# A change to a kernel

A Trainium2 kernel in raw Bass. Each change is traced through the code before it is run; then its result is given, and at the end why.

## The inputs

From the reference program:

~~~python
kernel_name = 'mk_gnn_resnorm_d4_gnn_r16_e3bad9'
~~~

The reference program's inputs, by name, type and shape:

~~~text
x: float32 [3125, 256]
src: int32 [100000]
dst: int32 [100000]
edge_type_8: int32 [100000]
edge_weight: float32 [100000]
edge_weight_n2: float32 [100000]
L0_gnn_gamma: float32 [256]
L0_gnn_beta: float32 [256]
L0_gnn_W_in: float32 [256, 256]
L0_gnn_b_in: float32 [256]
L0_gnn_W_out: float32 [256, 256]
L0_gnn_b_out: float32 [256]
L0_gnn_W_x2i: float32 [512, 512]
L0_gnn_b_x2i: float32 [512]
L0_gnn_W_h2h: float32 [256, 512]
L1_gnn_basis: float32 [4, 256, 256]
L1_gnn_w_comp: float32 [8, 4]
L1_gnn_bias: float32 [256]
L2_gnn_W: float32 [256, 256]
L2_gnn_b_lin: float32 [256]
L2_gnn_att: float32 [4, 128]
L2_gnn_b_conv: float32 [256]
L3_gnn_weight: float32 [8, 256, 256]
L3_gnn_bias: float32 [256]
~~~

## The kernel

This version passes the check below. Parts that the changes do not touch are left out, as marked.

~~~python
from contextlib import ExitStack
import numpy as np
import concourse.bass as bass
from concourse import mybir
F32 = mybir.dt.float32
BF16 = mybir.dt.bfloat16
I32 = mybir.dt.int32
I16 = mybir.dt.int16
ALU = mybir.AluOpType
ACT = mybir.ActivationFunctionType
AX = mybir.AxisListType
P = 128
N = 3125
E = 100000
D = 256
R = 8
NB = 4
H = 4
DH = D // H
T = -(-N // P)
# ... lines 21 to 26 stand in the diff
EC = -(-E // (P * BODY)) * BODY
EH = EC // 2
PAIRS = -(-E // (2 * P)) + T
CH = -(-2 * PAIRS // BODY) * BODY
CHP = -(-(P * EC + BUCKETS * (2 * P - 1)) // (2 * P)) * 2 + GRP
LOOPS = CH // BODY
EPS = 1e-5
MAXN = 1.0 - 0.004
LARGEST = float(np.float32(1.0 - 1e-7))
STEP = 2.0 ** 100
class Count:
    def __init__(self, eng, sem):
        self.eng, self.sem, self.n, self.base, self.k = eng, sem, 0, None, 0
    def step(self, ins):
        ins.then_inc(self.sem, 1)
        if self.base is None:
            self.n += 1
        else:
            self.k += 1
    def value(self):
        return self.n if self.base is None else self.base + self.k
    def wait(self, but=0):
        self.eng.wait_ge(self.sem, self.value() - but)
    def enter(self, i, per):
        assert self.base is None or self.k == self.per, (self.k, self.per)
        self.base, self.k, self.per = i * per + self.n, 0, per
    def leave(self, count):
        assert self.k == self.per, (self.k, self.per)
        self.n, self.base = self.n + count * self.per, None
class Mem:
# ... lines 57 to 63 left out
    def sb(self, name, shape, dt=F32):
        return self.ctx.enter_context(self.nc.sbuf_tensor(f"{self.tag}_{name}", shape, dt))
    def ps(self, name, shape, dt=F32):
        return self.ctx.enter_context(self.nc.psum_tensor(f"{self.tag}_{name}", shape, dt))
    def sem(self, name):
        self.sems.append(self.nc.alloc_semaphore(f"{self.tag}_{name}"))
        return self.sems[-1]
class Shared:
    pass
def make_constants(nc, g):
    with ExitStack() as ctx:
        m = Mem(nc, ctx, "const")
        made = m.sem("made")
        nums = m.sb("nums", [P, CHP], I32)
        pair_nums = m.sb("pair_nums", [P, CHP // 2], I32)
        block = ctx.enter_context(nc.Block())
        @block.gpsimd
        def _(pool):
# ... lines 82 to 88 stand in the diff
            nc.gpsimd.tensor_copy(g.iota[:], nums[:])
            nc.gpsimd.tensor_copy(g.pair_start[:], pair_nums[:])
            nc.gpsimd.tensor_copy(g.iota_b[:], nums[:, 0:P])
            nc.gpsimd.affine_select(out=g.ident[:], in_=g.ident[:], compare_op=ALU.not_equal, fill=1.0,
# ... lines 93 to 100 stand in the diff
    with ExitStack() as ctx:
        m = Mem(nc, ctx, "sort")
        e_end = [m.sb("e_dst", [P, EC], I32), m.sb("e_src", [P, EC], I32)]
        e_type = m.sb("e_type", [P, EC], I32)
        e_w = [m.sb("e_w_in", [P, EC]), m.sb("e_w_out", [P, EC])]
        empty = g.tmp.rearrange("p t d -> p (t d)")[:, 0:CHP * 4].rearrange("p (c w) -> p c w", w=4)
# ... lines 107 to 132 stand in the diff
        tick = m.sem("tick")
        landed = [m.sem(f"landed_{r}") for r in range(RING)]
        rec_in = m.sem("rec_in")
        gamma, beta, mean, rstd, var, tmp = (m.sb(n, [P, D]) for n in ("gamma", "beta", "mean", "rstd", "var", "tmp"))
        ones_last = m.sb("ones_last", [P, P])
        p_mean = m.ps("p_mean", [P, 2, 512])
        x_in, masked, summed, squared, h_ready, h_out = (m.sem(n) for n in (
            "x_in", "masked", "summed", "squared", "h_ready", "h_out"))
# ... lines 141 to 143 left out
        rest = E - full * EC
        steps = EC // BODY
        @block.sync
        def _(sp):
            sp.wait_ge(filled, 1)
            for tile, arr in ((e_end[0], dst), (e_end[1], src), (e_type, etype), (e_w[0], w_in), (e_w[1], w_out)):
                sp.dma_start(tile[0:full, :], arr[0:full * EC].rearrange("(p c) -> p c", c=EC)).then_inc(edges_in, 16)
                sp.dma_start(tile[full:P, 0:rest], arr[full * EC:E].rearrange("(p c) -> p c", p=1)).then_inc(edges_in, 16)
# ... lines 152 to 157 left out
            sp.dma_start(g.x[0:LAST, T - 1, :], a["x"][(T - 1) * P:N, :]).then_inc(x_in, 16)
# ... lines 159 to 162 left out
            for k in range(2):
                for r in range(RING):
                    sp.wait_ge(landed[r], 16 * GRP * steps * (k + 1))
                sp.dma_start(g.rec[k][:].rearrange("p c w -> p (c w)"),
# ... lines 167 to 170 left out
        def _(dve):
            nc.vector.memset(e_end[0][:], NP)
            nc.vector.memset(e_end[1][:], NP)
            nc.vector.memset(e_type[:], 0)
            nc.vector.memset(e_w[0][:], 0.0)
            nc.vector.memset(e_w[1][:], 0.0).then_inc(filled, 1)
            c = Count(dve, vec_step)
            nc.vector.memset(g.x[:, T - 1, :], 0.0)
            c.step(nc.vector.memset(empty, 0.0))
            c.wait()
            nc.vector.memset(empty[:, :, 2], -1.0).then_inc(filled, 1)
            nc.vector.memset(zeros[:], 0.0)
# ... lines 183 to 234 stand in the diff
            v = Vector(nc, dve, c, roots)
            dve.wait_ge(summed, 1)
            v.ts(mean[:], p_mean[:, 0, 0:D], 1.0 / N, ALU.mult)
            v.tt(g.h, g.x[:], over_tiles(mean[:]), ALU.subtract)
            dve.wait_ge(emptied, 32)
            nc.vector.tensor_tensor(g.tmp, g.h, g.h, ALU.mult).then_inc(squared, 1)
            dve.wait_ge(summed, 2)
            v.ts(var[:], p_mean[:, 1, 0:D], 1.0 / N, ALU.mult, EPS, ALU.add)
            v.sqrt(rstd[:], var[:], tmp[:])
            v.recip(rstd[:], rstd[:])
            v.tt(rstd[:], rstd[:], gamma[:], ALU.mult)
            v.tt(g.h, g.h, over_tiles(rstd[:]), ALU.mult)
            v.tt(g.h, g.h, over_tiles(beta[:]), ALU.add)
# ... lines 248 to 262 stand in the diff
                last = nc.tensor.matmul(p_mean[:, 0, 0:D], g.ones_f[:], g.x[:, t, :], start=t == 0, stop=t == T - 1)
            last.then_inc(summed, 1)
            pe.wait_ge(masked, 2)
            pe.wait_ge(squared, 1)
            for t in range(T):
                last = nc.tensor.matmul(p_mean[:, 1, 0:D], ones_last[:] if t == T - 1 else g.ones_f[:],
                                        g.tmp[:, t, :], start=t == 0, stop=t == T - 1)
            last.then_inc(summed, 1)
        @block.scalar
        def _(act):
            def stage(k, at, r):
                s = slice(r * GRP, (r + 1) * GRP)
                nc.scalar.copy(ring_place[:, s], place[k][:, bass.ds(at, GRP)])
                nc.scalar.copy(ring_rec[:, s, :], records[k][:, bass.ds(at, GRP), :]).then_inc(staged, 1)
            for k in range(2):
                act.wait_ge(placed, k + 1)
                if k:
                    roots.root(act, rstd[:], var[:])
                for r in range(RING):
                    if k:
                        act.wait_ge(landed[r], 16 * GRP * steps)
                    stage(k, r * GRP, r)
                with act.Fori(1, steps) as i:
                    for r in range(RING):
                        act.wait_ge(landed[r], i * (16 * GRP) + 16 * GRP * steps * k)
# ... lines 288 to 293 stand in the diff
                                    base=LAST, pattern=[[0, P]], channel_multiplier=-1).then_inc(masked, 1)
            pool.wait_ge(emptied, 32)
            for k in range(2):
                with pool.Fori(0, steps) as i:
                    for r in range(RING):
                        pool.wait_ge(staged, i * RING + (r + 1 + RING * steps * k))
                        pool.sem_inc(tick, 1)
                        for j in range(r * GRP, (r + 1) * GRP):
                            pool.indirect_dma_start(rec_dram[k].ap(), bass.IndirectOffsetOnAxis(
                                ap=ring_place[:, j:j + 1], axis=0), ring_rec[:, j, :], None).then_inc(landed[r], 16)
def aggregate(nc, g, tag, k, table, words, word, acc, weighted, ones_column):
    width = words + ones_column
    with ExitStack() as ctx:
        m = Mem(nc, ctx, tag)
        rows = m.sb("rows", [P, BODY, width])
        hot = m.sb("hot", [P, BODY, P])
        ring_row = m.sb("ring_row", [P, BODY], I32)
        sums = m.ps("sums", [P, 2 * RING, 512])
        ready = m.sem("ready")
        staged = m.sem("staged")
        tick = m.sem("tick")
        hot_ready = m.sem("hot_ready")
        summed = m.sem("summed")
        psum_free = m.sem("psum_free")
        added = m.sem("added")
        landed = [m.sem(f"landed_{r}") for r in range(RING)]
        block = ctx.enter_context(nc.Block())
        @block.scalar
        def _(act):
            def stage(at, r):
                nc.scalar.copy(ring_row[:, r * GRP:(r + 1) * GRP],
                               g.rec[k][:, bass.ds(at, GRP), word]).then_inc(staged, 1)
            for r in range(RING):
                stage(r * GRP, r)
            with act.Fori(1, LOOPS) as i:
# ... lines 329 to 332 left out
        def _(pool):
            if ones_column:
                nc.gpsimd.memset(rows[:, :, words:width], 1.0).then_inc(ready, 1)
            with pool.Fori(0, LOOPS) as i:
                for r in range(RING):
                    pool.wait_ge(staged, i * RING + (r + 1))
                    pool.sem_inc(tick, 1)
                    for j in range(r * GRP, (r + 1) * GRP):
                        pool.indirect_dma_start(rows[:, j, 0:words], None, table, bass.IndirectOffsetOnAxis(
                            ap=ring_row[:, j:j + 1], axis=0)).then_inc(landed[r], 16)
        @block.tensor
        def _(pe):
            if ones_column:
                pe.wait_ge(ready, 1)
            with pe.Fori(0, LOOPS) as i:
                for r in range(RING):
                    pe.wait_ge(landed[r], i * (16 * GRP) + 16 * GRP)
                    pe.wait_ge(hot_ready, i * RING + (r + 1))
                    pe.wait_ge(psum_free, i * RING + (r + 1))
                    for q in range(GRP):
                        j = r * GRP + q
                        last = nc.tensor.matmul(sums[:, 2 * r + q // 2, 0:width], hot[:, j, :], rows[:, j, :],
                                                start=q % 2 == 0, stop=q % 2 == 1)
                    last.then_inc(summed, 1)
        @block.vector
        def _(dve):
            def build(at, r):
                for q in range(GRP):
                    last = nc.vector.tensor_scalar(
                        hot[:, r * GRP + q, :], g.iota[:, 0:P], g.rec[k][:, bass.ds(at + q, 1), 2],
                        g.rec[k][:, bass.ds(at + q, 1), 3] if weighted else None,
                        ALU.is_equal, ALU.mult if weighted else ALU.bypass)
                last.then_inc(hot_ready, 1)
            dve.sem_inc(psum_free, RING)
            build(0, 0)
            with dve.Fori(0, LOOPS) as i:
                tiles = tiles_of(nc, mybir.EngineType.DVE, g.pair_tile[k], i * (BODY // 2), BODY // 2)
                for r in range(RING):
                    build(i * BODY + (r + 1) * GRP, (r + 1) % RING)
                    dve.wait_ge(summed, i * RING + (r + 1))
                    for q in range(2):
# ... lines 374 to 376 left out
                        last = nc.vector.tensor_tensor(at, sums[:, 2 * r + q, 0:width], at, ALU.add)
                        last.then_inc(added, 1)
                    dve.wait_ge(added, i * (2 * RING) + (2 * r + 2))
                    dve.sem_inc(psum_free, 1)
class Vector:
    def __init__(self, nc, dve, count, roots=None):
        self.nc, self.dve, self.c, self.roots, self.asked = nc, dve, count, roots, 0
    def did(self, ins):
        self.c.step(ins)
        self.c.wait()
# ... lines 387 to 396 left out
    def sqrt(self, out, x, tmp):
        self.asked += 1
        self.dve.sem_inc(self.roots.asked, 1)
# ... lines 400 to 409 left out
class Roots:
    def __init__(self, nc, m):
        self.nc, self.asked, self.given, self.k = nc, m.sem("root_asked"), m.sem("root_given"), 0
# ... lines 413 to 419 left out
        self.mean, self.var, self.tmp, self.root = (m.sb(n, [P, T]) for n in ("ln_mean", "ln_var", "ln_tmp", "ln_root"))
# ... lines 421 to 441 left out
def normalise(nc, g, ln, dve, c, v):
    stats, mean, var, tmp = ln.stats, ln.mean, ln.var, ln.tmp
# ... lines 444 to 448 left out
    c.wait()
# ... lines 450 to 460 left out
def gated_update(nc, g, a):
    with ExitStack() as ctx:
# ... lines 463 to 476 left out
        tmp = m.sb("tmp", [P, D])
# ... lines 478 to 481 left out
        cleared, loaded, product, copied, staged, turn, back, gates, acted, vec, done = (m.sem(n) for n in (
# ... lines 483 to 497 left out
        def _(pe):
            pe.wait_ge(loaded, 144)
            for n in range(2):
                for i in range(2):
                    if n + i:
                        pe.wait_ge(copied, 2 * n + i)
                    for s in range(2):
                        last = nc.tensor.matmul(p_w[:], w_first[:, n, s, i * P:(i + 1) * P], w_x[:, 2 * n + s, :],
                                                start=s == 0, stop=s == 1)
                    last.then_inc(product, 1)
# ... lines 508 to 522 left out
            def step(t, b):
                transposes(t + 1, 1 - b)
                products(t, b)
# ... lines 526 to 529 left out
        def _(act):
            act.sem_inc(acted, 2)
            def stage(t, b):
                nc.scalar.copy(tile[:, b, 0, :], g.acc[:, bass.ds(t, 1), 0:D].rearrange("p t d -> p (t d)")).then_inc(staged, 1)
                nc.scalar.copy(tile[:, b, 1, :], g.acc2[:, bass.ds(t, 1), 0:D].rearrange("p t d -> p (t d)")).then_inc(staged, 1)
# ... lines 535 to 542 left out
            def step(t, b):
                back_of(t + 1, 1 - b)
                stage(t + 2, b)
                tanhs(t, b)
# ... lines 547 to 555 left out
        def _(dve):
# ... lines 557 to 564 left out
            dve.sem_inc(done, 2)
# ... lines 566 to 570 left out
            def stage(t, b):
                nc.vector.tensor_copy(side[:, b, :], sides[:, bass.ds(t, 1), :].rearrange("p t d -> p (t d)")).then_inc(staged, 1)
                nc.vector.tensor_copy(tile[:, b, 2, :], g.h[:, bass.ds(t, 1), :].rearrange("p t d -> p (t d)")).then_inc(staged, 1)
# ... lines 574 to 577 left out
            def update(t, b):
# ... lines 579 to 586 left out
                dve.sem_inc(done, 1)
            def step(t, b):
                back_of(t + 1, 1 - b)
                stage(t + 2, b)
                update(t, b)
# ... lines 592 to 600 left out
def relation_tables(nc, g, a, tag, t_dram, relational):
    parts = 2 if relational else 1
    with ExitStack() as ctx:
# ... lines 604 to 614 left out
        loaded, made, staged, turn, back, mixing, unmixed, product, low_out, high_out = (m.sem(n) for n in (
            "loaded", "made", "staged", "turn", "back", "mixing", "unmixed", "product", "low_out", "high_out"))
        stored = [m.sem(f"stored_{q}") for q in range(2)]
# ... lines 618 to 620 left out
        def _(sp):
# ... lines 622 to 625 left out
            else:
                sp.dma_start(w[:, 0, :, :], a["L1_gnn_basis"].rearrange("b i o -> (b i) o")
                             .rearrange("(r p) o -> p r o", p=P)).then_inc(loaded, 16)
                for n in range(P // R):
                    sp.dma_start(comp[n * R:(n + 1) * R, :], a["L1_gnn_w_comp"]).then_inc(loaded, 16)
# ... lines 631 to 642 left out
        def _(pool):
            if not relational:
                pool.wait_ge(loaded, loads)
                for s in range(2):
                    nc.gpsimd.tensor_copy(mix[:, s, :].rearrange("p (j b) -> p j b", b=NB),
                                          comp[:].unsqueeze(1).broadcast_to([P, P // NB, NB])).then_inc(made, 1)
                pool.wait_ge(made, 2)
                for s in range(2):
                    v = mix[:, s, :].rearrange("p (j b) -> p j b", b=NB)
                    nc.gpsimd.affine_select(out=v, in_=v, compare_op=ALU.is_ge, fill=0.0, base=P * s,
                                            pattern=[[-R, P // NB], [0, NB]], channel_multiplier=1).then_inc(made, 1)
                pool.wait_ge(made, 4)
                for s in range(2):
                    v = mix[:, s, :].rearrange("p (j b) -> p j b", b=NB)
                    nc.gpsimd.affine_select(out=v, in_=v, compare_op=ALU.is_ge, fill=0.0, base=R - 1 - P * s,
                                            pattern=[[R, P // NB], [0, NB]], channel_multiplier=-1).then_inc(made, 1)
        @block.tensor
        def _(pe):
            pe.wait_ge(loaded, loads)
            if not relational:
                pe.wait_ge(made, 6)
            with pe.Fori(0, T) as t:
                pe.wait_ge(staged, t + 1)
                for s in range(2):
                    last = nc.tensor.transpose(p_t[:, s, :], tile[:, s * P:(s + 1) * P], g.ident[:])
                last.then_inc(turn, 1)
                pe.wait_ge(back, t + 1)
                if not relational:
                    for s in range(2):
                        last = nc.tensor.matmul(p_m[:], mix[:, s, :], turned[:, s, :], start=s == 0, stop=s == 1)
                    last.then_inc(mixing, 1)
# ... lines 674 to 676 left out
                for q in range(4):
                    for s in range(parts):
                        last = nc.tensor.matmul(p_o[:, q, :, :], turned[:, s, :] if relational else mixed[:],
                                                w[:, s, 2 * q:2 * q + 2, :], start=s == 0, stop=s == parts - 1)
                    if q % 2:
                        last.then_inc(product, 1)
        @block.scalar
        def _(act):
            act.sem_inc(low_out, 1)
# ... lines 686 to 700 left out
        def _(dve):
            dve.sem_inc(high_out, 1)
# ... lines 703 to 723 left out
def relu_update(nc, g, tag, bias_ap, after=None, out=None):
    with ExitStack() as ctx:
        m = Mem(nc, ctx, tag)
        bias = m.sb("bias", [P, D])
        loaded, vec, ready, stored = m.sem("loaded"), m.sem("vec"), m.sem("ready"), m.sem("stored")
# ... lines 729 to 734 left out
        def _(sp):
            sp.dma_start(bias[:], row_of_all(bias_ap)).then_inc(loaded, 16)
            if out is not None:
# ... lines 738 to 740 left out
                sp.dma_start(out[(T - 1) * P:N, :], g.x[0:LAST, T - 1, :]).then_inc(stored, 16)
                sp.wait_ge(stored, 32)
        @block.vector
        def _(dve):
# ... lines 745 to 752 left out
            dve.sem_inc(ready, 1)
def hyperbolic_prepare(nc, g, a, lx_dram, msg_dram, sj_dram):
    with ExitStack() as ctx:
# ... lines 756 to 763 left out
        loaded, staged, turn, back, product, copied, vec, logs, lx_out, lx_in, scored, tables, thrown, tanhs, lns = (
            m.sem(n) for n in ("loaded", "staged", "turn", "back", "product", "copied", "vec", "logs", "lx_out",
                               "lx_in", "scored", "tables", "thrown", "tanhs", "lns"))
        logs_of = {n: m.sem(f"log_of_{n}") for n in "xur"}
# ... lines 768 to 771 left out
        y, tmp = g.y, g.tmp
# ... lines 773 to 795 left out
        def _(pe):
            pe.wait_ge(loaded, 48)
            with pe.Fori(0, T) as t:
                pe.wait_ge(staged, t + 1)
                for q in range(2):
                    last = nc.tensor.transpose(p_t[:, q, :], tile[:, q * P:(q + 1) * P], g.ident[:])
# ... lines 802 to 804 left out
                for q in range(2):
                    last = nc.tensor.matmul(p_w[:, 0:D], turned[:, q, :], w[:, q, :], start=q == 0, stop=q == 1)
                last.then_inc(product, 1)
        @block.scalar
        def _(act):
            act.sem_inc(copied, 1)
            with act.Fori(0, T) as t:
# ... lines 812 to 814 left out
                nc.scalar.copy(y[:, bass.ds(t, 1), :].rearrange("p t d -> p (t d)"), p_w[:, 0:D]).then_inc(copied, 1)
# ... lines 816 to 828 left out
        def _(dve):
# ... lines 830 to 839 left out
            def arctanh_over(out, n, which, t1, t2, t3, turn_no):
# ... lines 841 to 846 left out
                dve.sem_inc(logs_of[which], 1)
# ... lines 848 to 877 left out
            dve.sem_inc(logs_of["u"], 1)
# ... lines 879 to 922 left out
            dve.sem_inc(logs, 1)
# ... lines 924 to 930 left out
            dve.sem_inc(scored, 1)
def neighbour_max(nc, g, sj_dram):
    PER = GRP * H
    with ExitStack() as ctx:
# ... lines 935 to 941 left out
        tmp = m.sb("tmp", [P, T, H])
        rest = m.sb("rest", [P, (T + 1) * 2 * H])
        p_t = m.ps("p_t", [P, 2, H, P])
        staged, tick, taken, vec, copied, turn, reduced, placed, away_ready = (m.sem(n) for n in (
            "staged", "tick", "taken", "vec", "copied", "turn", "reduced", "placed", "away_ready"))
        landed = [m.sem(f"landed_{r}") for r in range(RING)]
# ... lines 948 to 950 left out
        def _(act):
            def stage(at, r):
                nc.scalar.copy(ring_row[:, r * GRP:(r + 1) * GRP],
                               g.rec[0][:, bass.ds(at, GRP), 0]).then_inc(staged, 1)
            act.wait_ge(placed, 1)
            def distance(at, r):
                for q in range(GRP):
                    last = nc.scalar.activation(away[:, r * GRP + q, :], g.iota[:, 0:P], ACT.Abs, scale=STEP,
                                                bias=minus_local[:, bass.ds(at + q, 1)])
                last.then_inc(away_ready, 1)
# ... lines 961 to 969 left out
            act.sem_inc(turn, 1)
            with act.Fori(0, T) as t:
                act.wait_ge(turn, t + 1)
                nc.scalar.copy(four[:].rearrange("p h n -> p (h n)"),
                               low[:, bass.ds(t, 1), :, :].rearrange("p t h n -> p (t h n)")).then_inc(copied, 1)
        @block.gpsimd
        def _(pool):
            with pool.Fori(0, LOOPS) as i:
                for r in range(RING):
                    pool.wait_ge(staged, i * RING + (r + 1))
                    pool.sem_inc(tick, 1)
# ... lines 981 to 984 left out
        def _(pe):
            with pe.Fori(0, T) as t:
                pe.wait_ge(copied, t + 1)
                pe.wait_ge(reduced, t + 1)
                for h in range(H):
                    last = nc.tensor.transpose(p_t[:, 0, h, :], four[:, h, :], g.ident[:])
                last.then_inc(turn, 1)
        @block.vector
        def _(dve):
            c = Count(dve, vec)
            v = Vector(nc, dve, c)
            nc.vector.tensor_scalar(minus_local[:], g.rec[0][:, :, 2], -STEP, None, ALU.mult).then_inc(placed, 1)
            v.did(nc.vector.memset(g.big[:, 0:(T + 1) * H * P], STEP))
            t = Count(dve, taken)
            def turn_of(i):
                t.enter(i, RING * PER)
                tiles = tiles_of(nc, mybir.EngineType.DVE, g.pair_tile[0], i * (BODY // 2), BODY // 2)
                for r in range(RING):
                    dve.wait_ge(away_ready, i * RING + (r + 1))
                    dve.wait_ge(landed[r], i * (16 * GRP) + 16 * GRP)
                    for q in range(GRP):
                        for h in range(H):
                            if not (isinstance(i, int) and i + r + q == 0):
                                t.wait(H - 1)
# ... lines 1009 to 1016 left out
            t.wait()
            dve.sem_inc(reduced, 1)
# ... lines 1019 to 1037 left out
def attend(nc, g, msg_dram):
    W = D + H
    PARTS = 3 * 2 * H
    with ExitStack() as ctx:
# ... lines 1042 to 1045 left out
        hot = m.sb("hot", [P, BODY, P])
        hot_t = m.sb("hot_t", [P, 2, GRP, P], BF16)
        seen = m.sb("seen", [P, GRP, 2 * H])
# ... lines 1049 to 1054 left out
        (staged, tick, hot_ready, widened, turn, back, looked, alphas, exps, ready, summed, added, vec, psum_free) = (
            m.sem(n) for n in ("staged", "tick", "hot_ready", "widened", "turn", "back", "looked", "alphas", "exps", "ready",
                               "summed", "added", "vec", "psum_free"))
        landed = [m.sem(f"landed_{r}") for r in range(RING)]
        block = ctx.enter_context(nc.Block())
        @block.gpsimd
        def _(pool):
            with pool.Fori(0, LOOPS) as i:
                for r in range(RING):
                    pool.wait_ge(staged, i * RING + (r + 1))
                    pool.sem_inc(tick, 1)
# ... lines 1066 to 1069 left out
        def _(act):
            def stage(at, r):
                nc.scalar.copy(ring_row[:, r * GRP:(r + 1) * GRP],
                               g.rec[0][:, bass.ds(at, GRP), 0]).then_inc(staged, 1)
# ... lines 1074 to 1078 left out
            def widen(i, r):
                act.wait_ge(hot_ready, i * RING + (r + 1))
                s = slice((r % RING) * GRP, (r % RING + 1) * GRP)
                nc.scalar.copy(hot[:, s, :], hot_b[:, s, :]).then_inc(widened, 1)
# ... lines 1083 to 1100 left out
        def _(pe):
            def turn_over(i, r):
                pe.wait_ge(hot_ready, i * RING + (r + 1))
                for q in range(GRP):
                    last = nc.tensor.transpose(p_t[:, r % 2, q, :], hot_b[:, (r % RING) * GRP + q, :], g.ident_b[:])
                last.then_inc(turn, 1)
            def look(i, r, tiles):
                pe.wait_ge(back, i * RING + (r + 1))
                for q in range(GRP):
                    last = nc.tensor.matmul(p_s[:, r % 2, PARTS * q:PARTS * (q + 1)], hot_t[:, r % 2, q, :],
                                            g.sm3[:, bass.ds(tiles[q // 2], 1), :].rearrange("p t s -> p (t s)"),
                                            start=True, stop=True)
                last.then_inc(looked, 1)
            def turn_of(i, last_turn=False):
                tiles = tiles_of(nc, mybir.EngineType.PE, g.pair_tile[0], i * (BODY // 2) + 2, BODY // 2)
                for r in range(RING):
# ... lines 1117 to 1124 left out
                    for q in range(GRP):
                        last = nc.tensor.matmul(sums[:, 2 * (r % 2) + q // 2, 0:W], hot[:, r * GRP + q, :],
                                                weighted[:, r * GRP + q, :], start=q % 2 == 0, stop=q % 2 == 1)
                    last.then_inc(summed, 1)
# ... lines 1129 to 1135 left out
        def _(dve):
            c = Count(dve, vec)
            v = Vector(nc, dve, c)
            def one_hot(i, r, q):
                made = nc.vector.tensor_scalar(hot_b[:, (r % RING) * GRP + q, :], g.iota_b[:],
                                               g.rec[0][:, bass.ds(i * BODY + (r * GRP + q), 1), 2], None,
                                               ALU.is_equal)
                if q == GRP - 1:
                    made.then_inc(hot_ready, 1)
# ... lines 1145 to 1147 left out
            def add(i, r, tiles):
# ... lines 1149 to 1155 left out
                dve.sem_inc(psum_free, 1)
            def scores(i, r, one_hot=None):
# ... lines 1158 to 1161 left out
                def then(ins, q=None):
# ... lines 1163 to 1165 left out
                    c.wait()
# ... lines 1167 to 1173 left out
                dve.sem_inc(alphas, 1)
            def turn_of(i, first=False, last_turn=False):
# ... lines 1176 to 1181 left out
                for r in range(RING):
                    dve.wait_ge(exps, i * RING + (r + 1))
                    for q in range(r * GRP, (r + 1) * GRP):
                        last = nc.vector.tensor_tensor(
# ... lines 1186 to 1188 left out
                    last.then_inc(ready, 1)
# ... lines 1190 to 1192 left out
                    if not (first and r == 0):
                        before = tiles[2 * r:2 * r + 2]
                        add(i, r - 1, before) if r else add(i - 1, RING - 1, before)
            dve.sem_inc(psum_free, 2)
# ... lines 1197 to 1207 left out
def hyperbolic_finish(nc, g, a, msg_dram, o_dram):
    W = D + H
    with ExitStack() as ctx:
# ... lines 1211 to 1214 left out
        total = m.sb("total", [P, T, H])
        square, norm, scale, t1 = (m.sb(n, [P, T]) for n in ("square", "norm", "scale", "t1"))
        roots, ln = Roots(nc, m), NormTiles(m)
        loaded, alphas, exps, vec, divided, out_stored, out_in, norms, tanhs = (m.sem(n) for n in (
            "loaded", "alphas", "exps", "vec", "divided", "out_stored", "out_in", "norms", "tanhs"))
        block = ctx.enter_context(nc.Block())
        y, tmp = g.y, g.tmp
        flat = o_dram.ap().rearrange("n (q d) -> (n q) d", d=DH)
        @block.sync
        def _(sp):
# ... lines 1225 to 1227 left out
            for h in range(H):
                sp.dma_start(flat[h * N:h * N + (T - 1) * P, :].rearrange("(t p) d -> p t d", p=P),
                             y[:, 0:T - 1, h * DH:(h + 1) * DH]).then_inc(out_stored, 16)
                sp.dma_start(flat[h * N + (T - 1) * P:(h + 1) * N, :],
# ... lines 1232 to 1235 left out
            sp.dma_start(y[0:LAST, T - 1, :], o_dram.ap()[(T - 1) * P:N, :]).then_inc(out_in, 16)
# ... lines 1237 to 1245 left out
        def _(dve):
# ... lines 1247 to 1251 left out
            v.tt(own[:], own[:], g.sm[:, 0:T, H:2 * H], ALU.subtract)
            dve.sem_inc(alphas, 1)
            dve.wait_ge(exps, 1)
            dve.wait_ge(loaded, 32)
            v.tt(total[:], g.acc[:, 0:T, D:W], own[:], ALU.add)
            v.ts(total[:], total[:], 1e-15, ALU.max)
            v.recip(total[:], total[:])
            for h in range(H):
                cols = slice(h * DH, (h + 1) * DH)
                v.tt(y[:, :, cols], y[:, :, cols], over_features(own[:, :, h], DH), ALU.mult)
                v.tt(y[:, :, cols], y[:, :, cols], g.acc[:, 0:T, cols], ALU.add)
                v.tt(y[:, :, cols], y[:, :, cols], over_features(total[:, :, h], DH), ALU.mult)
            dve.sem_inc(divided, 1)
# ... lines 1265 to 1271 left out
            dve.sem_inc(norms, 1)
# ... lines 1273 to 1281 left out
def build(nc, a, out):
    dram = lambda name, shape: nc.dram_tensor(name, shape, F32)
    h_dram = dram("batch_normed", (NP, D))
    t_dram = [dram(f"relation_rows_{n}", (NP * R, D)) for n in range(2)]
    lx_dram, o_dram = dram("log_rows", (NP, D)), dram("attended", (NP, D))
    msg_dram, sj_dram = dram("messages", (NP, D + H)), dram("scores", (NP, H))
    with ExitStack() as ctx:
        m = Mem(nc, ctx, "g")
        g = Shared()
        g.iota = m.sb("iota", [P, CHP])
        g.pair_start = m.sb("pair_start", [P, CHP // 2])
# ... lines 1293 to 1299 stand in the diff
        g.pair_tile = [m.sb(f"pair_tile_{k}", [P, CHP // 2], I32) for k in range(2)]
        make_constants(nc, g)
        g.x = m.sb("x", [P, T, D])
        g.acc = m.sb("acc", [P, T + 1, D + H])
        g.si, g.sj = m.sb("si", [P, T, H]), m.sb("sj", [P, T, H])
        g.sm = m.sb("sm", [P, T + 1, 2 * H])
        g.sm3 = m.sb("sm3", [P, T + 1, 3 * 2 * H], BF16)
        g.big = m.sb("big", [P, (T + 1) * H * P])
        g.h = g.big[:, 0:T * D].rearrange("p (t d) -> p t d", d=D)
        g.acc2 = g.big[:, T * D:T * D + (T + 1) * (D + 1)].rearrange("p (t d) -> p t d", d=D + 1)
        g.y = g.h
        g.tmp = g.big[:, T * D:2 * T * D].rearrange("p (t d) -> p t d", d=D)
# ... lines 1312 to 1327 left out
def clear(nc, parts):
    with ExitStack() as ctx:
        block = ctx.enter_context(nc.Block())
        @block.vector
        def _(dve):
            for part in parts:
                nc.vector.memset(part, 0.0)
_TURNED = {"L0_gnn_W_in": "L0_gnn_W_in_T", "L0_gnn_W_out": "L0_gnn_W_out_T", "L2_gnn_W": "L2_gnn_W_T"}
def kernel(**inputs):
# ... lines 1337 to 1348 left out
    out = nc.dram_tensor("out_0", (N, D), F32, kind="ExternalOutput").ap()
    build(nc, args, out)
    return _run(nc, [arrays], core_ids=[0]).results[0]["out_0"]
~~~

## The check

Each version is built for the chip and then run in the instruction-level simulator with its race detector on. The run must end, and the outputs must be finite and agree with the reference within bounds. A version can fail by a data race, a semaphore race, a deadlock, NaN or inf, wrong values, a read of memory that it has not written, or a refusal by the build. The simulator fills memory that was never written with NaN and refuses most reads of bytes that still belong to an earlier tile.

## Change 1, to the kernel above

~~~diff
--- before.py
+++ after.py
@@ -21,6 +21,7 @@
 NP = T * P
 LAST = N - (T - 1) * P
 BUCKETS = T + 1
+B32 = 32
 GRP = 4
 RING = 4
 BODY = GRP * RING
@@ -82,7 +83,7 @@
             nc.gpsimd.iota(nums[:], [[1, CHP]], base=0, channel_multiplier=0).then_inc(made, 1)
             nc.gpsimd.iota(pair_nums[:], [[2 * P, CHP // 2]], base=0, channel_multiplier=0).then_inc(made, 1)
             nc.gpsimd.memset(g.ident[:], 0.0).then_inc(made, 1)
-            nc.gpsimd.memset(g.minus_upto[:], -1.0).then_inc(made, 1)
+            nc.gpsimd.memset(g.earlier[:], 1.0).then_inc(made, 1)
             nc.gpsimd.memset(g.ones_b[:], 1.0)
             nc.gpsimd.memset(g.ones_f[:], 1.0)
             pool.wait_ge(made, 4)
@@ -93,8 +94,8 @@
                                     base=0, pattern=[[-1, P]], channel_multiplier=1).then_inc(made, 1)
             pool.wait_ge(made, 5)
             nc.gpsimd.tensor_copy(g.ident_b[:], g.ident[:])
-            nc.gpsimd.affine_select(out=g.minus_upto[:], in_=g.minus_upto[:], compare_op=ALU.is_ge, fill=0.0,
-                                    base=0, pattern=[[-1, P]], channel_multiplier=1)
+            nc.gpsimd.affine_select(out=g.earlier[:], in_=g.earlier[:], compare_op=ALU.is_gt, fill=0.0,
+                                    base=0, pattern=[[1, P]], channel_multiplier=-1)
 def sort_edges(nc, g, a, h_dram):
     src, dst, etype, w_in, w_out = (a[n] for n in ("src", "dst", "edge_type_8", "edge_weight", "edge_weight_n2"))
     rec_dram = [nc.dram_tensor(f"records_by_{k}", (P * CHP, 4), F32) for k in ("dst", "src")]
@@ -107,26 +108,42 @@
         records = [g.acc[:].rearrange("p t d -> p (t d)")[:, k * EC * 4:(k + 1) * EC * 4]
                    .rearrange("p (c w) -> p c w", w=4) for k in range(2)]
         place = [m.sb(f"place_{k}", [P, EC], I32) for k in range(2)]
-        tile_no = m.sb("tile_no", [P, EC], I32)
-        local = m.sb("local", [P, EC], I32)
-        hot = m.sb("hot", [P, EC], BF16)
-        zeros = m.sb("zeros", [P, EH])
-        running = m.sb("running", [P, EC])
-        rank = m.sb("rank", [P, EC])
-        pos = m.sb("pos", [P, EC])
-        pos_i = m.sb("pos_i", [P, EC], I32)
-        base = m.sb("base", [P, 1])
-        end_i = m.sb("end_i", [P, 2], I32)
-        tile_count = m.sb("tile_count", [P, CHP // 2])
+        early = g.rec[1][:].rearrange("p c w -> p (c w)")
+        tile_no, local = early[:, 0:EC].bitcast(I32), early[:, EC:2 * EC].bitcast(I32)
+        running, rest_of = early[0:B32, 2 * EC:3 * EC], early[0:B32, 3 * EC:4 * EC]
+        tile_b = m.sb("tile_b", [P, EC], BF16)
+        in_h = (T * D * 2) // EC
+        hots_h = g.big[:, 0:T * D].bitcast(BF16)[:, 0:in_h * EC].rearrange("p (b c) -> p b c", c=EC)
+        hots_own = m.sb("hots", [P, BUCKETS - in_h, EC], BF16)
+        hot_of = [hots_h[:, b, :] if b < in_h else hots_own[:, b - in_h, :] for b in range(BUCKETS)]
+        row_of = m.sb("row_of", [P, 2 * B32 - 1], BF16)
+        pick = m.sb("pick", [3 * B32, BUCKETS, P], BF16)
+        below = m.sb("below", [B32, B32])
+        zeros = m.sb("zeros", [B32, EH])
+        middle = m.sb("middle", [B32, EC], BF16)
+        parts = m.sb("parts", [3 * B32, EC], BF16)
+        sizes = m.sb("sizes", [B32, 3])
+        sizes_i = m.sb("sizes_i", [B32, 2], I32)
+        passed = m.sb("passed", [B32, CHP // 2], BF16)
+        spare = g.tmp.rearrange("p t d -> p (t d)")[:, CHP * 4:CHP * 4 + 3 * EC]
+        rank, pos = spare[:, 0:EC], spare[:, EC:2 * EC]
+        pos_i = spare[:, 2 * EC:3 * EC].bitcast(I32)
         ring_rec = m.sb("ring_rec", [P, BODY, 4])
         ring_place = m.sb("ring_place", [P, BODY], I32)
-        before = m.ps("before", [P, 2, 512])
+        ranks = m.ps("ranks", [P, 2, 2, 512])
         total = m.ps("total", [P, 2, 512])
         filled = m.sem("filled")
         edges_in = m.sem("edges_in")
         emptied = m.sem("emptied")
         hot_ready = m.sem("hot_ready")
+        totaled = m.sem("totaled")
+        sized = m.sem("sized")
+        based = m.sem("based")
+        split = m.sem("split")
+        tiled = m.sem("tiled")
         ranked = m.sem("ranked")
+        picked = m.sem("picked")
+        masks = m.sem("masks")
         vec_step = m.sem("vec_step")
         placed = m.sem("placed")
         staged = m.sem("staged")
@@ -183,52 +200,75 @@
             dve.wait_ge(edges_in, 160)
             for k in range(2):
                 key, other, rec = e_end[k], e_end[1 - k], records[k]
-                nc.vector.memset(tile_count[:], 0.0)
-                nc.vector.memset(base[:], 0.0)
-                nc.vector.memset(pos[:], 0.0)
-                nc.vector.tensor_scalar(tile_no[:], key[:], 7, None, ALU.arith_shift_right)
-                nc.vector.tensor_scalar(local[:], key[:], P - 1, None, ALU.bitwise_and)
+                c.step(nc.vector.tensor_scalar(tile_no, key[:], 7, None, ALU.arith_shift_right))
+                nc.vector.tensor_scalar(local, key[:], P - 1, None, ALU.bitwise_and)
                 nc.vector.tensor_scalar(rec[:, :, 0], other[:], float(N - 1), None, ALU.min)
                 nc.vector.tensor_copy(rec[:, :, 3], e_w[k][:])
-                c.step(nc.vector.scalar_tensor_tensor(rank[:], other[:], float(R), e_type[:], ALU.mult, ALU.add))
+                c.step(nc.vector.scalar_tensor_tensor(rank, other[:], float(R), e_type[:], ALU.mult, ALU.add))
                 c.wait()
-                nc.vector.tensor_copy(rec[:, :, 2], local[:])
-                c.step(nc.vector.tensor_scalar(rec[:, :, 1], rank[:], float(N * R - 1), None, ALU.min))
+                c.step(nc.vector.tensor_copy(tile_b[:], tile_no))
+                nc.vector.tensor_copy(rec[:, :, 2], local)
+                c.step(nc.vector.tensor_scalar(rec[:, :, 1], rank, float(N * R - 1), None, ALU.min))
                 c.wait()
-                with dve.Fori(0, BUCKETS) as b:
-                    c.enter(b, 8)
-                    nc.vector.tensor_scalar(hot[:], tile_no[:], g.iota[:, bass.ds(b, 1)], None,
+                if k:
+                    dve.wait_ge(ranked, BUCKETS * k)
+                for b in range(BUCKETS):
+                    nc.vector.tensor_scalar(hot_of[b], tile_b[:], float(b), None,
                                             ALU.is_equal).then_inc(hot_ready, 1)
-                    dve.wait_ge(ranked, b + (1 + BUCKETS * k))
-                    for h in range(2):
-                        c.step(nc.vector.tensor_tensor_scan(
-                            running[:, h * EH:(h + 1) * EH], total[:, h, 0:EH], zeros[:],
-                            base[:] if h == 0 else running[:, EH - 1:EH], ALU.add, ALU.max))
-                        c.wait()
-                    c.step(nc.vector.tensor_tensor(rank[:].rearrange("p (h c) -> p h c", h=2),
-                                                   running[:].rearrange("p (h c) -> p h c", h=2),
-                                                   before[:, :, 0:EH], ALU.add))
-                    c.step(nc.vector.tensor_scalar(end_i[:, 0:1], running[:, EC - 1:EC], float(2 * P - 1), None,
-                                                   ALU.add))
+                dve.wait_ge(totaled, k + 1)
+                for h in range(2):
+                    c.step(nc.vector.tensor_tensor_scan(
+                        running[:, h * EH:(h + 1) * EH], total[0:B32, h, 0:EH], zeros[:],
+                        0.0 if h == 0 else running[:, EH - 1:EH], ALU.add, ALU.max))
                     c.wait()
-                    c.step(nc.vector.tensor_scalar(end_i[:, 1:2], end_i[:, 0:1], 8, 8, ALU.arith_shift_right,
-                                                   ALU.arith_shift_left))
+                c.step(nc.vector.tensor_scalar(sizes_i[:, 0:1], running[:, EC - 1:EC], float(2 * P - 1), None, ALU.add))
+                c.wait()
+                c.step(nc.vector.tensor_scalar(sizes_i[:, 1:2], sizes_i[:, 0:1], 8, 8, ALU.arith_shift_right,
+                                               ALU.arith_shift_left))
+                c.wait()
+                c.step(nc.vector.tensor_copy(sizes[:, 0:1], sizes_i[:, 1:2]))
+                c.wait()
+                dve.sem_inc(sized, 1)
+                dve.wait_ge(based, k + 1)
+                c.step(nc.vector.tensor_copy(sizes[:, 1:2], ranks[0:B32, 0, 0, 0:1]))
+                c.wait()
+                c.step(nc.vector.tensor_tensor(sizes[:, 2:3], sizes[:, 0:1], sizes[:, 1:2], ALU.add))
+                for h in range(2):
+                    cols = slice(h * EH, (h + 1) * EH)
+                    c.step(nc.vector.scalar_tensor_tensor(running[:, cols], running[:, cols], sizes[:, 1:2],
+                                                          total[0:B32, h, 0:EH], ALU.add, ALU.subtract))
+                c.wait()
+                c.step(nc.vector.tensor_scalar(passed[:], g.pair_start[0:B32, :], sizes[:, 2:3], None, ALU.is_ge))
+                c.step(nc.vector.tensor_copy(parts[0:B32, :], running))
+                c.wait()
+                c.step(nc.vector.tensor_tensor(rest_of, running, parts[0:B32, :], ALU.subtract))
+                c.wait()
+                c.step(nc.vector.tensor_copy(middle[:], rest_of))
+                c.wait()
+                nc.vector.tensor_copy(parts[B32:2 * B32, :], middle[:])
+                c.step(nc.vector.tensor_tensor(rest_of, rest_of, middle[:], ALU.subtract))
+                c.wait()
+                nc.vector.tensor_copy(parts[2 * B32:3 * B32, :], rest_of).then_inc(split, 1)
+                dve.wait_ge(tiled, k + 1)
+                nc.vector.tensor_scalar(g.pair_tile[k][:], ranks[:, 1, 1, 0:CHP // 2], float(T), None,
+                                        ALU.min).then_inc(picked, 1)
+                if k == 0:
+                    c.step(nc.vector.memset(pos, 0.0))
                     c.wait()
-                    nc.vector.tensor_copy(base[:], end_i[:, 1:2])
-                    c.step(nc.vector.copy_predicated(pos[:], hot[:].bitcast(I16), rank[:]))
-                    c.wait()
-                    c.step(nc.vector.scalar_tensor_tensor(tile_count[:], g.pair_start[:], base[:], tile_count[:],
-                                                          ALU.is_ge, ALU.add))
-                    c.wait()
-                    c.step(nc.vector.tensor_copy(end_i[:, 0:1], end_i[:, 1:2]))
-                c.leave(BUCKETS)
-                nc.vector.tensor_scalar(g.pair_tile[k][:], tile_count[:], float(T), None, ALU.min)
-                c.step(nc.vector.tensor_copy(pos_i[:], pos[:]))
+                for b in range(BUCKETS):
+                    dve.wait_ge(ranked, BUCKETS * k + b + 1)
+                    if b:
+                        dve.wait_ge(picked, (BUCKETS + 1) * k + b + 1)
+                    nc.vector.copy_predicated(pos.rearrange("p (h c) -> p h c", h=2),
+                                              hot_of[b].bitcast(I16).rearrange("p (h c) -> p h c", h=2),
+                                              ranks[:, b % 2, :, 0:EH]).then_inc(picked, 1)
+                dve.wait_ge(picked, (BUCKETS + 1) * (k + 1))
+                c.step(nc.vector.tensor_copy(pos_i, pos))
                 c.wait()
-                nc.vector.tensor_scalar(tile_no[:], pos_i[:], 7, None, ALU.arith_shift_right)
-                c.step(nc.vector.tensor_scalar(local[:], pos_i[:], P - 1, None, ALU.bitwise_and))
+                nc.vector.tensor_scalar(tile_no, pos_i, 7, None, ALU.arith_shift_right)
+                c.step(nc.vector.tensor_scalar(local, pos_i, P - 1, None, ALU.bitwise_and))
                 c.wait()
-                c.step(nc.vector.scalar_tensor_tensor(place[k][:], local[:], float(CHP), tile_no[:], ALU.mult,
+                c.step(nc.vector.scalar_tensor_tensor(place[k][:], local, float(CHP), tile_no, ALU.mult,
                                                       ALU.add))
                 c.wait()
                 dve.sem_inc(placed, 1)
@@ -248,15 +288,28 @@
             dve.sem_inc(h_ready, 1)
         @block.tensor
         def _(pe):
+            pe.wait_ge(masks, 8)
             for k in range(2):
-                with pe.Fori(0, BUCKETS) as b:
-                    pe.wait_ge(hot_ready, b + (1 + BUCKETS * k))
+                for b in range(BUCKETS):
+                    pe.wait_ge(hot_ready, BUCKETS * k + b + 1)
                     for h in range(2):
-                        nc.tensor.matmul(before[:, h, 0:EH], g.minus_upto[:], hot[:, h * EH:(h + 1) * EH],
-                                         start=True, stop=True)
+                        last = nc.tensor.matmul(total[0:B32, h, 0:EH], row_of[:, B32 - 1 - b:2 * B32 - 1 - b],
+                                                hot_of[b][:, h * EH:(h + 1) * EH], start=b == 0, stop=b == BUCKETS - 1)
+                last.then_inc(totaled, 1)
+                pe.wait_ge(sized, k + 1)
+                nc.tensor.matmul(ranks[0:B32, 0, 0, 0:1], below[:], sizes[:, 0:1],
+                                 start=True, stop=True).then_inc(based, 1)
+                pe.wait_ge(split, k + 1)
+                nc.tensor.matmul(ranks[:, 1, 1, 0:CHP // 2], g.ones_b[0:B32, :], passed[:],
+                                 start=True, stop=True).then_inc(tiled, 1)
+                for b in range(BUCKETS):
+                    pe.wait_ge(picked, (BUCKETS + 1) * k + b)
                     for h in range(2):
-                        last = nc.tensor.matmul(total[:, h, 0:EH], g.ones_b[:], hot[:, h * EH:(h + 1) * EH],
-                                                start=True, stop=True)
+                        cols = slice(h * EH, (h + 1) * EH)
+                        nc.tensor.matmul(ranks[:, b % 2, h, 0:EH], g.earlier[:], hot_of[b][:, cols],
+                                         start=True, stop=False)
+                        last = nc.tensor.matmul(ranks[:, b % 2, h, 0:EH], pick[:, b, :], parts[:, cols],
+                                                start=False, stop=True)
                     last.then_inc(ranked, 1)
             pe.wait_ge(x_in, 64)
             for t in range(T):
@@ -288,6 +341,19 @@
                         stage(k, i * BODY + r * GRP, r)
         @block.gpsimd
         def _(pool):
+            nc.gpsimd.memset(row_of[:], 0.0).then_inc(masks, 1)
+            nc.gpsimd.memset(pick[:], 0.0).then_inc(masks, 1)
+            nc.gpsimd.memset(below[:], 1.0).then_inc(masks, 1)
+            pool.wait_ge(masks, 3)
+            nc.gpsimd.memset(row_of[:, B32 - 1:B32], 1.0).then_inc(masks, 1)
+            for n in range(3):
+                pool.wait_ge(masks, 4 + n)
+                nc.gpsimd.affine_select(out=pick[n * B32:(n + 1) * B32, :, :], in_=pick[n * B32:(n + 1) * B32, :, :],
+                                        compare_op=ALU.not_equal, fill=1.0, base=0,
+                                        pattern=[[1, BUCKETS], [0, P]], channel_multiplier=-1).then_inc(masks, 1)
+            pool.wait_ge(masks, 7)
+            nc.gpsimd.affine_select(out=below[:], in_=below[:], compare_op=ALU.is_gt, fill=0.0,
+                                    base=0, pattern=[[1, B32]], channel_multiplier=-1).then_inc(masks, 1)
             nc.gpsimd.memset(ones_last[:], 1.0).then_inc(masked, 1)
             pool.wait_ge(masked, 1)
             nc.gpsimd.affine_select(out=ones_last[:], in_=ones_last[:], compare_op=ALU.is_gt, fill=0.0,
@@ -1293,7 +1359,7 @@
         g.ident = m.sb("ident", [P, P])
         g.ident_b = m.sb("ident_b", [P, P], BF16)
         g.iota_b = m.sb("iota_b", [P, P], BF16)
-        g.minus_upto = m.sb("minus_upto", [P, P], BF16)
+        g.earlier = m.sb("earlier", [P, P], BF16)
         g.ones_b = m.sb("ones_b", [P, P], BF16)
         g.ones_f = m.sb("ones_f", [P, P])
         g.rec = [m.sb(f"rec_{k}", [P, CHP, 4]) for k in range(2)]
~~~

### Trace

1. The hunks, in order.
 - `B32 = 32` is added.
 - Constants: `g.minus_upto` becomes `g.earlier`, a memset of 1.0 and a strict select.
 - `sort_edges` storage: scratch moves into `g.rec[1]` (`early`) and `g.big` (`hots_h`, `spare`). New tiles are `tile_b`, `hots`, `pick`, `row_of`, `below`, `parts`, `middle`, `sizes`, `sizes_i`, `passed`. PSUM `before` (2 banks) becomes `ranks` (4 banks). Seven semaphores are added.
 - DVE: the `Fori` over buckets becomes an unrolled one-hot pass, one scan over 32 rows, a three-way bf16 split and 26 predicated copies.
 - PE: column sums into `total[0:B32]`, a base matmul, a tile count, then double-buffered ranks.
 - Pool: masks are built, counted by `masks`. `build` renames one tile.

2. Numbers: T=25, BUCKETS=26, EC=784, EH=392, CHP=840, CHP//2=420. `full`=127 and `rest`=432.

3. Constants. `made` reaches 4 through two iotas and the memsets of `ident` and `earlier`, so `wait_ge(made, 4)` precedes both selects. `earlier[p, f]` keeps 1 where f-p>0. As lhsT it counts lower partitions in the same column. The old form gave the inclusive sum minus the count of p>=m, which is the same number once the column's own total is removed.

4. Do the aliases fit? `early` needs 4*784=3136 of 3360 floats. `in_h`=12800//784=16, so `hots_h` takes 12544 of 12800 bf16 and `hots_own` holds 10 buckets. `spare` starts at 3360 in `g.tmp` and ends at 5712, under 6400, clear of `empty` (0 to 3360). All fit, and `hot_of` has exactly 26 entries.

5. Who else touches those bytes? `g.rec[1]` is loaded by sp for k=1 only after `landed` reaches the second total. Those scatters follow `staged`, which follows `placed`=2, which follows the last `place[1]` computation. `g.h` is first written by DVE after `wait_ge(summed, 1)`. PE raises `summed` after its rank matmuls, and DVE's own copies were waited with `picked`. `g.tmp` is rewritten by DVE after `emptied`, past the last `pos_i` read. These reuses are ordered.

6. Space in bytes. The printed global tiles add to about 146,096. The sort tiles add to 15,680 (edges) + 6,272 (`place`) + about 29,722 (new scratch) + 320 + 6,144 + 512 = about 58,650. The total of about 204,750 stands against roughly 212,992 usable, leaving about 8 KB. PSUM is 4+2+2=8 banks, exactly full.

7. Masks. Three memsets give 3; the `row_of` column memset gives 4; the `pick` selects wait for 4, 5, 6 and give 5, 6, 7; `below` waits for 7 and gives 8. PE waits for 8, so nothing unwritten is read. `pick[n*32+b, b, :]` is 1 if the select counts channels from the operand's first partition. The Trainium skill does not say how this select counts them; this remains a risk for n=1 and 2.

8. Column sums. The lhsT `row_of[:, 31-b:63-b]` has its one at column b; for b=0 it is 31:63, for b=25 it is 6:38, within 63. `start=b == 0` clears each `total` bank once and all later writes add. The halves lie in different banks, so the open groups do not clear each other's bits. Rows 26 to 31 become 0, not unwritten.

9. Scan and bases. `running` is inclusive, at most 100352, exact in fp32. Each scan is followed by `c.wait()`, so the second's initial value is fresh. Sizes round up to multiples of 256; empty rows give 255>>8=0. `below` sums k<m, the exclusive base, which equals the old recurrence because every base is a multiple of 256. The added `scalar_tensor_tensor` has one PSUM tensor input, `total`, which respects the one-PSUM-input rule stated in the Trainium skill's PSUM page. It yields base plus sums of earlier columns.

10. Tile count. Rows 26 to 31 have `sizes[:, 2]` equal to the final end, so they add only where bucket 25 also passes; the count can be 32 instead of 26, and the min with T gives 25 either way. `passed` is 0/1 in bf16, N=420 fits a bank.

11. Split. Positions stay below 2^17. The first bf16 leaves an integer remainder of at most 256 in size, the second leaves at most 1, the third is exact. Writes of `parts[32:64]` and `parts[64:96]` come from partitions 0 to 31 and start on quadrants. Both two-SBUF-input subtractions start in quadrant 0. Is `parts` complete when PE reads? The last copy carries `split`. The unsignalled copy to 32:64 stands before a later `c.step` and `c.wait()`, so it is finished too.

12. Rank ring, k=0. PE writes slot 0 at `picked`>=0, after `split`, which follows the DVE read of `ranks[0:B32, 0, 0, 0:1]`. Slot 1 waits for `picked`>=1, the read of the tile count. b=2 waits for 2, the copy of b=0. b=25 waits for 25 = 1+24, the copy of b=23. DVE for b=1 waits for 2, its own preceding copy. The end is 27.
 For k=1, PE's base matmul follows `sized`=2, which DVE raises after `picked`=27. The first rank matmul waits for 27. Bank overlap between PE and DVE is excluded throughout.

13. Could the two engines wait on each other? DVE raises all 26 `hot_ready` before waiting for `totaled`. PE raises `totaled`, then `based`, `tiled` and `ranked` in the order DVE waits for them. With no loop left, `Count` stays in its plain mode and its totals match. No cycle appears.

14. `pos` is cleared only for k=0. Padding keys 3200>>7=25 are in the last bucket, so every element is overwritten again for k=1. Rewriting `hot_of` for k=1 waits for `ranked`>=26, and the earlier DVE mask reads were covered by `picked`.

15. Operands of the copy: mask, `pos` and `ranks[:, b % 2, :, 0:EH]` are all [128, 2, 392]; the mask is bf16 1.0 seen as I16, nonzero. PSUM is read by DVE only. K=96 `pick` starts at partition 0 and adds after the `earlier` matmul in the same bank. The size-changing `bitcast(BF16)` keeps whole fp32 words, and its offset is 0.

16. Weighing: no ordering, range or arithmetic fault was found. The riskiest new access is PE's overwrite of a `ranks` slot, closed by `pe.wait_ge(picked, (BUCKETS + 1) * k + b)`. The residual doubt is the channel counting of the select at partitions 32 and 64, and the builder's acceptance of the new view. The forecast is that the version passes.

Verdict before the run: it passes the check (chance of passing: 83 in 100).

### Result

The version passed the check. It also gave the right result on a Trainium2 chip.

## Why change 1 passed

A near version failed with a data race:

~~~text
RaceCondition: Serialization hazard (Pool instruction with Q7 core 2 writing SBUF partitions 32-47 then Pool instruction with Q7 core 0 writing SBUF partitions 32-47): the earlier instruction is Pool instruction #21 and engine Pool is only synchronized with Pool instructions through #20 when the current instruction issues; two Q7 cores both reading, or both writing, the same 16 SBUF partitions at the same time can corrupt data and hang the Pool engine (seen on trn2 hardware). Make the Pool engine wait for the earlier instruction's completion before it issues the current one.
Earlier instruction:
[cut]
~~~

From that version to this one:

~~~diff
--- before.py
+++ after.py
@@ -289,5 +289,5 @@
         @block.tensor
         def _(pe):
-            pe.wait_ge(masks, 7)
+            pe.wait_ge(masks, 8)
             for k in range(2):
                 for b in range(BUCKETS):
@@ -346,9 +346,11 @@
             nc.gpsimd.memset(below[:], 1.0).then_inc(masks, 1)
             pool.wait_ge(masks, 3)
-            nc.gpsimd.memset(row_of[:, B32 - 1:B32], 1.0)
+            nc.gpsimd.memset(row_of[:, B32 - 1:B32], 1.0).then_inc(masks, 1)
             for n in range(3):
+                pool.wait_ge(masks, 4 + n)
                 nc.gpsimd.affine_select(out=pick[n * B32:(n + 1) * B32, :, :], in_=pick[n * B32:(n + 1) * B32, :, :],
                                         compare_op=ALU.not_equal, fill=1.0, base=0,
                                         pattern=[[1, BUCKETS], [0, P]], channel_multiplier=-1).then_inc(masks, 1)
+            pool.wait_ge(masks, 7)
             nc.gpsimd.affine_select(out=below[:], in_=below[:], compare_op=ALU.is_gt, fill=0.0,
                                     base=0, pattern=[[1, B32]], channel_multiplier=-1).then_inc(masks, 1)
~~~

The easiest place to break is the block of mask instructions on Pool. The cores of a Pool compute instruction count from its operand's start partition. For `row_of[:, B32 - 1:B32]`, which starts at 0, core 2 writes partitions 32-47; for `pick[n * B32:(n + 1) * B32, :, :]` with n=1, core 0 writes them. Two cores on the same 16 partitions is the hazard in the message, although the tensors differ.

In the near version the memset of the `row_of` column had no increment, and nothing between `pool.wait_ge(masks, 3)` and the selects waited for it. The message has Pool synchronized only through #20, with core 2 in #21 and then core 0 on partitions 32-47. Most likely #21 is that memset and the later instruction is the n=1 select; the n=0 select covers only 0-31.

Here the memset carries `.then_inc(masks, 1)`, and `pool.wait_ge(masks, 4 + n)` makes the selects wait for 4, 5 and 6. `pool.wait_ge(masks, 7)` completes the n=2 select before `below` and the full-height `ones_last` memset, whose core 4 covers 64-79. PE's threshold rises to 8 to match. The rule that Pool order is no barrier between cores is on the GPSIMD skill page; the same-partition write hazard comes from the message.

The trace in hindsight. The forecast was right. Step 7 comes nearest to what decided it: it counts `masks` correctly from 3 to 8. It uses that count only to show that PE reads finished masks, and never asks which Q7 core writes which partitions when the start moves from 0 to 32 and 64. The reason those waits are needed is therefore missing, and step 16 names the `ranks` overwrite as the riskiest access. Recounted, 784, 840, 58,650 bytes, 8 banks and the `picked` thresholds hold. The pass settles the doubts about the select's channel counting at partition 32, where step 7 rested on a guess, and about the builder's acceptance of the `bitcast` view.

To carry over. When new Pool compute instructions start at different partitions, map each one's cores from its own start.
